# A change to a kernel

A Trainium2 kernel in raw Bass. Each change is traced through the code before it is run; then its result is given, and at the end why.

## The inputs

From the reference program:

~~~python
kernel_name = 'mk_adj_ffn_d1_adj_r2_81d2a6'
_drawn_inputs = setup_inputs
def setup_inputs(seed: int=0):
    np.random.seed(seed)
    _w = jnp.asarray
    def _rec_inputs():
        import jax
        import jax.numpy as jnp
        _gk = jax.random.key(seed)
        x = -0.0002928 + 1 * jax.random.normal(jax.random.fold_in(_gk, 1), (2048, 512), jnp.float32)
        _a = jax.random.bernoulli(jax.random.fold_in(_gk, 2), 0.000976562, (2048, 2048))
        _af = _a.astype(jnp.float32)
        adj = _af
        return (x, adj)
    x, adj = _rec_inputs()
    def _L0_gnn_setup():
        import jax, jax.numpy as jnp
        import numpy as np
        import math
        SENT_DIM = 512
        N_SENT = 2048
        key = jax.random.key(seed)
        ks = jax.random.split(key, 8)
        D = SENT_DIM
        s = 1.0 / math.sqrt(D)
        return {'sent_embed': jax.random.normal(ks[0], (N_SENT, D), dtype=jnp.float32), 'adj_tensor': jax.random.randint(ks[1], (N_SENT, N_SENT), 0, 2).astype(jnp.float32), 'W_q': jax.random.uniform(ks[2], (D, D), jnp.float32, -s, s), 'b_q': jax.random.uniform(ks[3], (D,), jnp.float32, -s, s), 'W_k': jax.random.uniform(ks[4], (D, D), jnp.float32, -s, s), 'b_k': jax.random.uniform(ks[5], (D,), jnp.float32, -s, s), 'W_v': jax.random.uniform(ks[6], (D, D), jnp.float32, -s, s), 'b_v': jax.random.uniform(ks[7], (D,), jnp.float32, -s, s)}
    _L0_gnn_all = _L0_gnn_setup()
    _L0_gnn_in = {k: v for k, v in _L0_gnn_all.items() if k in ('W_q', 'b_q', 'W_k', 'b_k', 'W_v', 'b_v')}
    del _L0_gnn_all
    def _L0_ffn_setup():
        import jax, jax.numpy as jnp
        import numpy as np
        B, S, D, E, K, F = (2, 1024, 512, 8, 2, 1024)
        def _swiglu(x, wg, wu, wd):
            return jax.nn.silu(x @ wg) * (x @ wu) @ wd
        key = jax.random.key(seed)
        ks = jax.random.split(key, 9)
        std = 0.02
        return {'X': jax.random.normal(ks[0], (B, S, D), jnp.float32), 'Wr': jax.random.normal(ks[1], (D, E), jnp.float32) * std, 'Wg_s': jax.random.normal(ks[2], (D, F), jnp.float32) * std, 'Wu_s': jax.random.normal(ks[3], (D, F), jnp.float32) * std, 'Wd_s': jax.random.normal(ks[4], (F, D), jnp.float32) * std, 'Wg': jax.random.normal(ks[5], (E, D, F), jnp.float32) * std, 'Wu': jax.random.normal(ks[6], (E, D, F), jnp.float32) * std, 'Wd': jax.random.normal(ks[7], (E, F, D), jnp.float32) * std}
    _L0_ffn_all = _L0_ffn_setup()
    _L0_ffn_in = {k: v for k, v in _L0_ffn_all.items() if k in ('Wr', 'Wg_s', 'Wu_s', 'Wd_s', 'Wg', 'Wu', 'Wd')}
    del _L0_ffn_all
    return {'x': x, 'adj': adj, 'L0_gnn_W_q': _L0_gnn_in['W_q'], 'L0_gnn_b_q': _L0_gnn_in['b_q'], 'L0_gnn_W_k': _L0_gnn_in['W_k'], 'L0_gnn_b_k': _L0_gnn_in['b_k'], 'L0_gnn_W_v': _L0_gnn_in['W_v'], 'L0_gnn_b_v': _L0_gnn_in['b_v'], 'L0_ffn_Wr': _L0_ffn_in['Wr'], 'L0_ffn_Wg_s': _L0_ffn_in['Wg_s'], 'L0_ffn_Wu_s': _L0_ffn_in['Wu_s'], 'L0_ffn_Wd_s': _L0_ffn_in['Wd_s'], 'L0_ffn_Wg': _L0_ffn_in['Wg'], 'L0_ffn_Wu': _L0_ffn_in['Wu'], 'L0_ffn_Wd': _L0_ffn_in['Wd']}
def setup_inputs(seed=0):
    import zlib
    import numpy as np
    out = dict(_drawn_inputs(seed))
    spreads = {}
    factors = {'L0_gnn_b_q': 30.586, 'L0_gnn_b_k': 64.0, 'L0_gnn_b_v': 3.156}
    for name, (base, spread) in spreads.items():
        noise = np.random.default_rng([zlib.crc32(name.encode()), seed]).standard_normal(out[name].shape)
        drawn = base * np.exp(spread * noise) if base else spread * noise
        out[name] = jnp.asarray(drawn.astype(out[name].dtype))
    for name, factor in factors.items():
        out[name] = (out[name] * factor).astype(out[name].dtype)
    return out
~~~

## The kernel

This version passes the check below. Parts that the changes do not touch are left out, as marked.

~~~python
from contextlib import ExitStack
import concourse.bass as bass
from concourse import mybir
F32 = mybir.dt.float32
F32R = mybir.dt.float32r
I32 = mybir.dt.int32
U32 = mybir.dt.uint32
ALU = mybir.AluOpType
ACT = mybir.ActivationFunctionType
AX = mybir.AxisListType.X
P = 128
LN_EPS = 1e-5
MASKED = -10000.0
def gnn_moe(nc, x, adj, w_q, b_q, w_k, b_k, w_v, b_v, w_r, wg_s, wu_s, wd_s, wg, wu, wd, out):
    T, D = x.shape
    E, _, F = wg.shape
    NT = T // P
    DC = D // P
    FC = F // P
    KB = T // 512
    SCALE = 1.0 / float(D) ** 0.5
    assert D == 512 and F == 1024 and E == 8 and NT == 16
    BT = 512
    HEAD = 3
    PAD = HEAD + 1
    REGION = T + PAD * P
    TAILS = 34
    FIRST_SHARED = E + 1
    BLOCKS = E + 2
    def tiles(b):
        return HEAD if 1 <= b <= E else BT // P
    def width(b):
        return tiles(b) * P
    def adds(b):
        return sum(tiles(n) for n in range(min(b, E) + 1))
# ... lines 36 to 39 left out
    with ExitStack() as ctx:
        BASE = 16512
        def at(name, offset, shape, dtype=F32):
            return nc.alloc_sbuf_tensor_at(name, shape, dtype, offset=BASE + offset)
        K = 1024
# ... lines 45 to 47 left out
        A = {"h": at("A_h", 128 * K, [P, DC, D], F32R), "l": at("A_l", 136 * K, [P, DC, D], F32R)}
# ... lines 49 to 70 left out
        before = at("before", 196 * K, [P, P])
# ... lines 72 to 79 left out
                for s, o in enumerate(UNIT_AT)]
        up = [{"h": at(f"up{s}_h", o + 16 * K, [P, DC, 512], F32R), "l": at(f"up{s}_l", o + 24 * K, [P, DC, 512], F32R)}
              for s, o in enumerate(UNIT_AT)]
        dn = [{"h": at(f"dn{s}_h", o + 32 * K, [P, 4, D], F32R), "l": at(f"dn{s}_l", o + 40 * K, [P, 4, D], F32R)}
              for s, o in enumerate(UNIT_AT)]
        gate_raw = [at(f"gate{s}_raw", o + 8 * K, [P, DC, 512]) for s, o in enumerate(UNIT_AT)]
        up_raw = [at(f"up{s}_raw", o + 24 * K, [P, DC, 512]) for s, o in enumerate(UNIT_AT)]
        dn_raw = [at(f"dn{s}_raw", o + 40 * K, [P, 4, D]) for s, o in enumerate(UNIT_AT)]
        XQ_AT = [48 * K, 160 * K]
        xq = [{"h": at(f"xq{n}_h", o, [P, DC, BT], F32R), "l": at(f"xq{n}_l", o + 8 * K, [P, DC, BT], F32R)}
              for n, o in enumerate(XQ_AT)]
        xq_raw = [at(f"xq{n}_raw", o + 8 * K, [P, DC, BT]) for n, o in enumerate(XQ_AT)]
        y = [at(f"y{n}", o + 8 * K, [P, 4, D]) for n, o in enumerate(XQ_AT)]
        hT = {"h": at("hT_h", 176 * K, [P, 2, 512], F32R), "l": at("hT_l", 180 * K, [P, 2, 512], F32R)}
        hid = at("hid", 184 * K, [P, 2, 512])
        e_x = at("e_x", 188 * K, [P, 2, D])
# ... lines 96 to 101 stand in the diff
        early_up = at("early_up", 140 * K, [P, DC, 256])
        before_shared = at("before_shared", 112 * K, [P, 4, D])
        PRODUCTS = (("A11", "B11"), ("S1", "T1"), ("S3", "T3"), ("S2", "T2"), ("A12", "B21"), ("S4", "B22"), ("A22", "T4"))
        RIGHT_AT = {"B11": 48 * K, "B22": 56 * K, "T1": 120 * K, "T3": 128 * K, "T2": 136 * K, "B21": 144 * K, "T4": 152 * K}
        right, right_raw = {}, {}
        for name, o in RIGHT_AT.items():
            right[name] = {"h": at(f"{name}_h", o, [P, 2, BT], F32R), "l": at(f"{name}_l", o + 4 * K, [P, 2, BT], F32R)}
            right_raw[name] = at(f"{name}_raw", o + 4 * K, [P, 2, BT])
        right_raw["B12"] = at("B12_raw", 152 * K, [P, 2, BT])
        SETS = 3
        left, left_raw = [], []
        for n, o in enumerate((0, 14 * K, 188 * K)):
            left.append({"h": at(f"left{n}_h", o, [P, 7, 2, P], F32R), "l": at(f"left{n}_l", o + 7 * K, [P, 7, 2, P], F32R)})
            whole = at(f"left{n}_raw", o + 7 * K, [P, 7, 2, P])
            left_raw.append({name: whole[:, m, :, :] for m, (name, _) in enumerate(PRODUCTS)})
            left_raw[n]["A21"] = at(f"A21_{n}_raw", 28 * K + n * K, [P, 2, P])[:]
# ... lines 118 to 138 left out
        ident = keep("ident", [P, P])
# ... lines 140 to 196 left out
        bank = [ctx.enter_context(nc.psum_tensor(f"bank{n}", [P, 512], F32)) for n in range(8)]
        LAST_O = bank[3]
        sems = {}
        def sem(name):
            if name not in sems:
                sems[name] = ctx.enter_context(nc.semaphore(name))
            return sems[name]
        def wait(eng, name, value):
            if isinstance(value, int) and value <= 0:
                return
            eng.wait_ge(sem(name), value)
# ... lines 208 to 214 left out
        def product(pe, o, lhs, rhs, chunks, first=True, last=True):
            n = 0
            for c in chunks:
                for a, b in PASSES:
                    n += 1
                    mm = pe.matmul(o, lhs(a, c), rhs(b, c), start=first and n == 1,
                                   stop=last and n == 3 * len(chunks))
            return mm
# ... lines 223 to 225 left out
        def units(b):
            g = min(b, FIRST_SHARED)
            return 2 * g, 2 * g + 1
        LAST_UNIT = 2 * FIRST_SHARED + 1
        PIECES = 6
        def pieces_in(b, c):
            if b > FIRST_SHARED:
                return []
            if b == 0:
                plan = [(0, k) for k in range(2, PIECES)] + [(1, k) for k in range(PIECES)] + [(2, k) for k in range(PIECES)]
                ends = [2, 3, 6, 9, 12, 14, 16, 16]
                return plan[ends[c - 1] if c > 0 else 0:ends[c]]
            if c < 2:
                return []
            u = units(b)[1] + (c - 2) // 3
            return [(u, 2 * ((c - 2) % 3)), (u, 2 * ((c - 2) % 3) + 1)] if u <= LAST_UNIT else []
        def prepared_in(b, c):
# ... lines 243 to 250 stand in the diff
            return FC * sum(tiles(n) for n in range(b)) + c * tiles(b)
        def downs_to(n):
            return downs(n // FC, n % FC + 1) if n >= 0 else 0
        PAIR_N = FC * BLOCKS
        PAIR_W = PIECES * (LAST_UNIT + 1)
        PAIR_X = prepared(BLOCKS - 1)
# ... lines 257 to 263 stand in the diff
        RANKED = 13
        WARM = 14
        SETUP = {name: n + 1 for n, name in enumerate((
            "idle", "ident_zeros", "before", "ones", "neg_half", "base", "region",
            "iota8", "tail_no", "tok", "owner_zeros", "owner_fill", "ident", "triangle", "zero"))}
        CLEARS = 12
        CLEAR = HEAD * P // CLEARS
        @block.sync
        def _(sp):
            def load_x(t):
                sp.dma_start(x_place(t), rows(x, t)).then_inc(sem(f"x_in{t % 4}"), 16)
            sp.dma_start(bqk[:, 0, :], b_q.rearrange("(p c) -> p c", c=DC)).then_inc(sem("in_b"), 16)
            sp.dma_start(bqk[:, 1, :], b_k.rearrange("(p c) -> p c", c=DC)).then_inc(sem("in_b"), 16)
            for c in range(DC):
                for raw, w, name in ((wq_raw, w_q, "wq"), (wk_raw, w_k, "wk")):
                    sp.dma_start(raw[:, c, :], w.rearrange("(p c) n -> p c n", c=DC)[:, c, :]).then_inc(sem(f"in_{name}{c}"), 16)
            load_x(0)
# ... lines 281 to 345 left out
            wait(sp, "xq_l", prepared(0))
# ... lines 347 to 350 left out
            def load_rows(q):
                sp.dma_start(e_x[:, q % 2, :], slots[(q // HEAD) * REGION + q % HEAD * P:(q // HEAD) * REGION + (q % HEAD + 1) * P, :]
                             ).then_inc(sem(f"e_x_in{q % 2}"), 16)
# ... lines 354 to 357 left out
            with sp.Fori(0, E) as e:
                end = sp.value_load(table[0:1, bass.ds(e, 1)], min_val=HEAD * P, max_val=(E - 1) * REGION + T)
                sp.dma_start(slots[bass.ds(end, P), :], pad_row[:]).then_inc(sem("pad_out"), 16)
            sp.wait_ge(sem("pad_out"), 16 * E)
            def load_owners(b):
                r = (b - 1) * REGION
                sp.dma_start(q_owner[:, b % 2, 0:HEAD, :], owners[r:r + HEAD * P, :].rearrange("(k p) w -> p k w", p=P)
                             ).then_inc(sem(f"owner_in{b % 2}"), 16)
            def load_tail(t):
                row = sp.value_load(table[0:1, bass.ds(TAIL_ROW + t - 1, 1)], min_val=0, max_val=E * REGION - P)
                sp.dma_start(tail_x[:], slots[bass.ds(row, P), :]).then_inc(sem("tail_x_in"), 16)
            load_owners(1)
            load_tail(1)
            for b in range(1, E + 1):
                sp.wait_ge(sem("gate"), FC * b + 1)
                load_unit(2 * b + 1)
                wait(sp, "added", 16 * adds(b - 1))
                if b < E:
                    load_owners(b + 1)
                else:
                    load_turned(xq_raw[(b + 1) % 2], b + 1, f"in_x{b + 1}")
                load_unit(2 * b + 2)
                if b == 1:
                    sp.wait_ge(sem("tail_turned"), 1)
# ... lines 382 to 384 left out
                with sp.Fori(first, end) as t:
                    sp.wait_ge(sem("tail_turned"), t + 1)
                    load_tail(t + 2)
            b = FIRST_SHARED
# ... lines 389 to 398 left out
            def load_left(s):
                f = slice(s * P, (s + 1) * P)
                r = left_raw[s % SETS]
                for half in range(2):
                    c = slice(2 * half, 2 * half + 2)
# ... lines 404 to 407 left out
            wait(sp, "added", 16 * adds(E))
# ... lines 409 to 435 left out
        def _(pool):
            pool.memset(idle[:], 0.0).then_inc(sem("setup"), 1)
            pool.memset(ident[:], 0.0).then_inc(sem("setup"), 1)
# ... lines 439 to 454 left out
            pool.affine_select(out=ident[:], in_=ident[:], compare_op=ALU.not_equal, fill=1.0, base=0,
# ... lines 456 to 506 left out
            def add(b, k):
                at_ = tok[:, k, 0:1] if b == 0 else q_owner[:, b % 2, k, 1:2].bitcast(I32)
                n = adds(b - 1) + k if b > 0 else k
                pool.wait_ge(sem("y_done"), n + 1)
                pool.indirect_dma_start(acc, bass.IndirectOffsetOnAxis(ap=at_, axis=0), y[b % 2][:, k, :], None,
                                        compute_op=ALU.add).then_inc(sem("added"), 16)
                pool.wait_ge(sem("added"), 16 * (n + 1))
# ... lines 514 to 535 left out
        def _(pe):
# ... lines 537 to 540 left out
            def c2_part(o):
                pe.wait_ge(sem("bias_parts"), DC + o + 1)
                pe.wait_ge(sem("wq_l"), o + 1)
                mm = product(pe, bank[2][:], lambda a, o: bk[a][:, o, :], lambda b, o: wq[b][:, o, :], range(o, o + 1),
                             first=o == 0, last=o == DC - 1)
                if o == DC - 1:
                    mm.then_inc(sem("bias_ps"), 1)
            def A_part(o):
                pe.wait_ge(sem("wq_l"), o + 1)
                pe.wait_ge(sem("wk_l"), o + 1)
                for c in range(DC):
                    mm = product(pe, bank[4 + c][:], lambda a, o: wq[a][:, o, c * P:(c + 1) * P],
                                 lambda b, o: wk[b][:, o, :], range(o, o + 1), first=o == 0, last=o == DC - 1)
                    if o == DC - 1:
                        mm.then_inc(sem("A_ps"), 1)
# ... lines 556 to 562 left out
            def turn_values(c):
                for o in range(DC):
                    mm = pe.transpose(bank[c][:, o * P:(o + 1) * P], wv_raw[:, o, c * P:(c + 1) * P], ident[:])
                mm.then_inc(sem("wv_turned"), 1)
            def turn_input(t):
                pe.wait_ge(sem("ln1_done"), t + 1)
                wait(pe, "xnT_l", t - 1)
                for c in range(DC):
                    mm = pe.transpose(bank[t % 2][:, c * P:(c + 1) * P], xn[:, t % 2, c * P:(c + 1) * P], ident[:])
                mm.then_inc(sem("xn_turned"), 1)
# ... lines 573 to 597 left out
            def queries(j, half):
                for c in range(2):
                    m = 2 * half + c
                    mm = product(pe, bank[7][:, c * 256:(c + 1) * 256], lambda a, d: A[a][:, d, m * P:(m + 1) * P],
                                 lambda b, d: xnT[b][:, d, bass.ds(j * 256, 256)], range(DC))
                mm.then_inc(sem("y_ps"), 1)
# ... lines 604 to 607 left out
            def turn(i, b, g):
                pe.wait_ge(sem("exp_done"), i + 1)
                wait(pe, "pT_l", 4 * i + g - 1)
                for c in range(4):
                    k = 4 * g + c
                    mm = pe.transpose(bank[4 + g % 2][:, c * P:(c + 1) * P], sc[:, b, k * P:(k + 1) * P], ident[:])
                mm.then_inc(sem("p_turned"), 1)
# ... lines 615 to 622 left out
            def turn_normalised(i, b):
                wait(pe, "x2_done", i)
                wait(pe, "counts_read", i - 1)
                for c in range(DC):
                    mm = pe.transpose(bank[7][:, c * P:(c + 1) * P], x2row[1 - b][:, c * P:(c + 1) * P], ident[:])
                mm.then_inc(sem("x2_turned"), 1)
            def route_logits(i):
                wait(pe, "x2T_done", i)
                for c in range(DC):
                    mm = pe.matmul(bank[7][:, 0:E], x2T[:, c, :], w_r_sb[:, c, :], start=c == 0, stop=c == DC - 1)
                mm.then_inc(sem("logits"), 1)
# ... lines 634 to 706 left out
            def gate_chunk(b, c):
# ... lines 708 to 710 left out
                if c == 0:
                    wait(pe, "xq_l", prepared(b))
                if b == 0 and c >= 6:
                    wait(pe, "xq_l", prepared(0) + c - 5)
                wait(pe, "silu", n - 1)
# ... lines 716 to 726 left out
            def down_chunk(b, c, tail=None):
                n = FC * b + c
                u = units(b)[c // 4]
                wait(pe, "w_l", PIECES * u + 5 + c % 4 // 2)
                pe.wait_ge(sem("hT_l"), n + 1)
                if c == 0:
                    if 0 < b <= FIRST_SHARED:
                        wait(pe, "y_done", adds(b - 1))
                    if tail is not None:
                        wait(pe, "tail_y", tail)
                    wait(pe, "z_done", 4 * (b - FIRST_SHARED))
                for k in range(tiles(b)):
                    if b == 0 and c == 0 and k == 3:
                        pe.wait_ge(sem("counts_read"), NT)
                    product(pe, bank[4 + k][:], lambda a, _: hT[a][:, c % 2, k * P:(k + 1) * P],
                            lambda a, _: dn[u % 3][a][:, c % 4, :], range(1), first=c == 0, last=c == FC - 1
                            ).then_inc(sem("down"), 1)
            def turn_rows(q, to):
                pe.wait_ge(sem(f"e_x_in{q % 2}"), 16 * (q // 2 + 1))
# ... lines 746 to 757 stand in the diff
                    if b == 0 and c == 0:
                        count_picks(NT - 1)
                    if b == 0 and c == 1:
                        route_logits(NT)
                    if b == 0 and c == 2:
                        count_picks(NT)
# ... lines 764 to 781 stand in the diff
                        down_chunk(b, c - 1, tail)
                down_chunk(b, FC - 1)
            def tail_tile(b, t):
                a0, a1 = units(b)
                def project(w, u, o):
                    return product(pe, bank[o][:], lambda a, d: tail_xT[a][:, d, :], lambda a, d: w[u % 3][a][:, d, :], range(DC))
                def turn_hidden(f):
                    wait(pe, f"tail_hid{f}", t)
                    for c in range(4):
                        mm = pe.transpose(bank[5 + f][:, c * P:(c + 1) * P], hid[:, f, c * P:(c + 1) * P], ident[:])
                    mm.then_inc(sem(f"tail_hid_turned{f}"), 1)
                def down(f, chunks):
                    wait(pe, f"tail_hT_l{f}", t)
                    return product(pe, bank[4][:], lambda a, c: hT[a][:, f, c * P:(c + 1) * P],
# ... lines 796 to 803 stand in the diff
                wait(pe, "y_done", adds(b))
                turn_hidden(0)
                project(up, a1, 3).then_inc(sem("tail_up1"), 1)
                wait(pe, "tail_y", t)
# ... lines 808 to 814 stand in the diff
                u = units(FIRST_SHARED)[c // 4]
                pe.wait_ge(sem("hT_l"), PAIR_N + m + 1)
                if m == 0:
                    pe.wait_ge(sem("z_done"), 4)
                for k in range(4):
                    if m == FC:
                        pe.wait_ge(sem("combined"), 7 * (FC - 1) + (1, 5, 6, 7)[k])
                    product(pe, bank[(4 if m < FC else 0) + k][:], lambda a, _: hT[a][:, m % 2, k * P:(k + 1) * P],
                            lambda a, _: dn[u % 3][a][:, c % 4, :], range(1), first=c == 0, last=c == FC - 1
                            ).then_inc(sem("down"), 1)
            def pair_product(f, n):
                b = PRODUCTS[n][1]
                pe.wait_ge(sem("w_l"), PAIR_W + 2 * f + (1 if n < 4 else 2))
                if f == 0:
                    pe.wait_ge(sem("xq_l"), PAIR_X + n + 1)
                product(pe, bank[(7 * f + n) % 4][:], lambda h, d: left[f % SETS][h][:, n, d, :],
                        lambda h, d: right[b][h][:, d, :], range(2)).then_inc(sem("products"), 1)
            def pair_chunk(f):
                if f == 0:
                    pe.wait_ge(sem("silu"), PAIR_N)
# ... lines 835 to 867 left out
        def _(act):
            def copy(o, i, scale=None):
                return act.activation(o, i, ACT.Copy) if scale is None else act.activation(o, i, ACT.Copy, scale=scale)
            for c in range(DC):
                act.wait_ge(sem(f"in_wq{c}"), 16)
                copy(wq["h"][:, c, :], wq_raw[:, c, :]).then_inc(sem("wq_h"), 1)
                act.wait_ge(sem(f"in_wk{c}"), 16)
                copy(wk["h"][:, c, :], wk_raw[:, c, :]).then_inc(sem("wk_h"), 1)
# ... lines 876 to 878 left out
            def A_chunk(c):
                act.wait_ge(sem("A_ps"), c + 1)
                copy(A["h"][:, c, :], bank[4 + c][:]).then_inc(sem("A_h"), 1)
            def inputs(t):
                act.wait_ge(sem("xn_turned"), t + 1)
                copy(xnT["h"][:, :, t * P:(t + 1) * P], bank[t % 2][:].rearrange("p (c q) -> p c q", c=DC)).then_inc(sem("xnT_h"), 1)
            def values(t):
# ... lines 886 to 888 left out
                copy(v["h"][:, t, :], bank[2 + t % 2][:]).then_inc(sem("v_h"), 1)
# ... lines 890 to 896 left out
            def values_turned(c):
                act.wait_ge(sem("wk_l"), DC)
                act.wait_ge(sem("wv_turned"), c + 1)
                copy(wvT["h"][:, c, :], bank[c][:]).then_inc(sem("wvT_h"), 1)
# ... lines 901 to 912 left out
            def first_pieces(m, n):
                for k in range(m, n):
# ... lines 915 to 917 left out
                    if k < 2:
                        copy(xq[0]["h"][:, 2 * k:2 * k + 2, :], early_x[:, 2 * k:2 * k + 2, :]).then_inc(sem("xq_h"), 1)
                    elif k == 2:
                        act.wait_ge(sem("in_early_gate"), 16)
                        copy(gate[0]["h"][:, :, 0:256], early_gate[:]).then_inc(sem("w_h"), 1)
                    else:
                        act.wait_ge(sem("in_early_up"), 16)
                        copy(up[0]["h"][:, :, 0:256], early_up[:]).then_inc(sem("w_h"), 1)
            def queries(n, half):
                act.wait_ge(sem("yT_f"), n + 1)
                copy(yT["h"][:, 2 * half:2 * half + 2, :], y_f[:]).then_inc(sem("yT_h"), 1)
# ... lines 929 to 932 left out
            def group(i, g):
# ... lines 934 to 937 left out
                copy(pT["h"][:, g % 2, :], bank[4 + g % 2][:]).then_inc(sem("pT_h"), 1)
            def keep_turned(i):
                wait(act, "x2_turned", i)
                wait(act, "logits", i - 1)
                wait(act, "x2t_out", 16 * (i - 1))
                copy(x2T[:], bank[7][:].rearrange("p (c q) -> p c q", c=DC)).then_inc(sem("x2T_done"), 1)
# ... lines 944 to 997 left out
            def piece(u, k):
# ... lines 999 to 1007 left out
                else:
                    wait(act, f"in_dn{u % 3}", 16 * (u // 3 + 1))
                    o, i = dn[s]["h"][:, d:d + 2, :], dn_raw[s][:, d:d + 2, :]
                copy(o, i).then_inc(sem("w_h"), 1)
            def gate_unit(n):
                b, c = n // FC, n % FC
                w = width(b)
                act.wait_ge(sem("gate"), n + 1)
                wait(act, "hT_l", n - 1)
                act.activation(hid[:, c % 2, 0:w], bank[c % 2][:, 0:w], ACT.Silu).then_inc(sem("silu"), 1)
            def hidden(n):
                b, c = n // FC, n % FC
                w = width(b)
                act.wait_ge(sem("hid"), n + 1)
                wait(act, "down", downs_to(n - 2))
                copy(hT["h"][:, c % 2, 0:w], hid[:, c % 2, 0:w]).then_inc(sem("hT_h"), 1)
            def next_tokens(b, k, c):
# ... lines 1025 to 1033 stand in the diff
                        act.dma_start(e_x[:, q % 2, :], slots[r:r + P, :]).then_inc(sem(f"e_x_in{q % 2}"), 16)
                else:
                    act.wait_ge(sem(f"in_x{b + 1}"), 64)
# ... lines 1037 to 1043 stand in the diff
                for k in range(tiles(b)):
                    wait(act, "down", downs(b, FC - 1) + k + 1)
                    copy(y[b % 2][:, k, :], bank[4 + k][:], scale=q_owner[:, b % 2, k, 0:1] if b > 0 else None
                         ).then_inc(sem("y_done"), 1)
            def expert_block(b):
                for c in range(FC):
                    n = FC * b + c
                    todo = pieces_in(b, c)
                    gate_unit(n)
                    if b == 1 and c == 0:
                        results(0)
                    if b == 0 and c == 1:
                        router_exp(NT)
                    for u, k in todo[:1]:
                        piece(u, k)
                    if b == 0 and c == 0:
                        keep_turned(NT)
                    hidden(n)
                    if b == 0 and c == 1:
                        pick_exp(NT)
                    k = prepared_in(b, c)
                    if k is not None:
                        next_tokens(b, k, c)
                    if b == FIRST_SHARED and 4 <= c < FC - 1:
# ... lines 1068 to 1074 stand in the diff
                    for u, k in todo[1:]:
                        piece(u, k)
            def pair_right(m, n):
                for k in range(m, n):
                    name = PRODUCTS[k][1]
                    act.wait_ge(sem(f"in_x{E + 2}"), 128)
                    act.wait_ge(sem(f"in_x{E + 3}"), 128)
                    act.wait_ge(sem("summed"), 4)
                    copy(right[name]["h"][:], right_raw[name][:]).then_inc(sem("xq_h"), 1)
            def pair_left(s):
                act.wait_ge(sem(f"in_gate{s % SETS}"), set_in(s))
                act.wait_ge(sem(f"in_up{s % SETS}"), set_in(s))
                act.wait_ge(sem("summed"), 4 + 4 * (s + 1))
                for m, n in LEFT_PARTS:
                    copy(left[s % SETS]["h"][:, m:n, :, :], left_raw[s % SETS]["all"][:, m:n, :, :]).then_inc(sem("w_h"), 1)
            def pair_hidden(m):
                o = hid[:, m % 2, :] if m < FC else hid_2[:, m - FC, :]
                act.wait_ge(sem("hid"), PAIR_N + (2 * m + 1 if m < FC else 2 * FC))
                act.wait_ge(sem("down"), PAIR_DOWN + 4 * (m - 1) if m > 1 else downs(BLOCKS - 1, FC - 1 + m))
                copy(hT["h"][:, m % 2, :], o).then_inc(sem("hT_h"), 1)
            def pair_chunk(f):
                act.wait_ge(sem("products"), 7 * f + 1)
                wait(act, "combined", 7 * (f - 1) + 5)
                copy(p1[:], bank[7 * f % 4][:]).then_inc(sem("first_kept"), 1)
                if f > 0:
                    pair_hidden(f - 1)
                if f + 1 < FC:
                    pair_left(f + 1)
                act.wait_ge(sem("combined"), 7 * f + 5)
                act.activation(gate_1[:], gate_1[:], ACT.Silu).then_inc(sem("silu"), 1)
                act.wait_ge(sem("combined"), 7 * f + 6)
                act.activation(gate_2[:], gate_2[:], ACT.Silu).then_inc(sem("silu"), 1)
            def tail_tile(t):
                for f in range(2):
                    wait(act, f"tail_gate{f}", t)
                    act.activation(hid[:, f, :], bank[f][:], ACT.Silu).then_inc(sem(f"tail_silu{f}"), 1)
# ... lines 1111 to 1116 stand in the diff
                copy(tail_y[:], bank[4][:], scale=tail_owner[:, 0:1]).then_inc(sem("tail_y"), 1)
            for b in range(BLOCKS):
                expert_block(b)
                if 1 <= b <= E:
                    results(b)
                    if b == 1:
                        act.wait_ge(sem("table"), 1)
                    first = act.value_load(table[0:1, TAIL_FROM + b - 1:TAIL_FROM + b], min_val=1, max_val=TAILS - 1)
                    end = act.value_load(table[0:1, TAIL_FROM + b:TAIL_FROM + b + 1], min_val=2, max_val=TAILS - 1)
                    with act.Fori(first, end) as t:
                        tail_tile(t)
            for f in range(FC):
                pair_chunk(f)
            for m in range(FC - 1, 2 * FC):
                pair_hidden(m)
        @block.vector
        def _(dve):
            def minus(o, a, b):
                return dve.tensor_tensor(o, a, b.bitcast(F32), ALU.subtract)
# ... lines 1136 to 1162 left out
            for c in range(DC):
                for w, raw, name in ((wq, wq_raw, "wq"), (wk, wk_raw, "wk")):
                    dve.wait_ge(sem(f"{name}_h"), c + 1)
                    minus(w["l"][:, c, :], raw[:, c, :], w["h"][:, c, :]).then_inc(sem(f"{name}_l"), 1)
# ... lines 1167 to 1169 left out
            def A_chunk(c):
                dve.wait_ge(sem("A_h"), c + 1)
                minus(A["l"][:, c, :], bank[4 + c][:], A["h"][:, c, :]).then_inc(sem("A_done"), 1)
            def inputs(t):
                dve.wait_ge(sem("xnT_h"), t + 1)
                part = slice(t * P, (t + 1) * P)
                minus(xnT["l"][:, :, part], bank[t % 2][:].rearrange("p (c q) -> p c q", c=DC),
                      xnT["h"][:, :, part]).then_inc(sem("xnT_l"), 1)
            def values(t):
# ... lines 1179 to 1181 left out
                minus(v["l"][:, t, :], bank[2 + t % 2][:], v["h"][:, t, :]).then_inc(sem("v_l"), 1)
            def values_turned(c):
                dve.wait_ge(sem("wvT_h"), c + 1)
                minus(wvT["l"][:, c, :], bank[c][:], wvT["h"][:, c, :]).then_inc(sem("wvT_l"), 1)
# ... lines 1186 to 1204 left out
            for c in range(DC):
                dve.tensor_tensor_reduce(out=diag[:], in0=bank[4][:, c * P:(c + 1) * P], in1=ident[:], scale=1.0, scalar=0.0,
# ... lines 1207 to 1210 left out
            def scaled_queries(n, half):
# ... lines 1212 to 1214 left out
                for c in range(2):
                    m = 2 * half + c
                    ins = dve.tensor_scalar(y_f[:, c, :], bank[7][:, c * 256:(c + 1) * 256], c1[:, m:m + 1], SCALE,
                                            ALU.add, ALU.mult)
                ins.then_inc(sem("yT_f"), 1)
            def first_pieces(m, n):
                for k in range(m, n):
                    if k < 2:
                        dve.wait_ge(sem("xq_h"), k + 1)
                        minus(xq[0]["l"][:, 2 * k:2 * k + 2, :], early_x[:, 2 * k:2 * k + 2, :],
                              xq[0]["h"][:, 2 * k:2 * k + 2, :]).then_inc(sem("xq_l"), 1)
                    elif k == 2:
                        dve.wait_ge(sem("w_h"), 1)
                        minus(gate[0]["l"][:, :, 0:256], early_gate[:], gate[0]["h"][:, :, 0:256]).then_inc(sem("w_l"), 1)
                    else:
                        dve.wait_ge(sem("w_h"), 2)
                        minus(up[0]["l"][:, :, 0:256], early_up[:], up[0]["h"][:, :, 0:256]).then_inc(sem("w_l"), 1)
# ... lines 1232 to 1234 left out
            def queries_low(n, half):
                dve.wait_ge(sem("yT_h"), n + 1)
                minus(yT["l"][:, 2 * half:2 * half + 2, :], y_f[:], yT["h"][:, 2 * half:2 * half + 2, :]).then_inc(sem("yT_l"), 1)
# ... lines 1238 to 1245 left out
            def fill_zeros(i, b, n):
                part = sc[:, b, n * 512:(n + 1) * 512]
                dve.wait_ge(sem("scored"), 4 * i + n + 1)
                wait(dve, "filled", 4 * i + n)
                dve.tensor_scalar(fill[:], part, 0.0, MASKED, ALU.is_equal, ALU.mult).then_inc(sem("zeros"), 1)
# ... lines 1251 to 1253 left out
                dve.tensor_tensor_reduce(out=part, in0=part, in1=fill[:], scale=1.0, scalar=-3.0e38, op0=ALU.add,
# ... lines 1255 to 1259 left out
            def group(i, g):
                n = 4 * i + g
                dve.wait_ge(sem("pT_h"), n + 1)
                minus(pT["l"][:, g % 2, :], bank[4 + g % 2][:], pT["h"][:, g % 2, :]).then_inc(sem("pT_l"), 1)
# ... lines 1264 to 1280 left out
            def row_normalised(i, b):
                wait(dve, "x2_turned", i - 2)
# ... lines 1283 to 1289 left out
            def then_route(i, ins):
                steps[0] += 1
                ins.then_inc(sem("routing"), 1)
# ... lines 1293 to 1413 left out
            def piece(u, k):
# ... lines 1415 to 1418 left out
                if k < 4:
                    w, raw = (up[s], up_raw[s]) if k % 2 else (gate[s], gate_raw[s])
                    ins = minus(w["l"][:, :, f:f + 256], raw[:, :, f:f + 256], w["h"][:, :, f:f + 256])
                else:
                    ins = minus(dn[s]["l"][:, d:d + 2, :], dn_raw[s][:, d:d + 2, :], dn[s]["h"][:, d:d + 2, :])
                ins.then_inc(sem("w_l"), 1)
            def gated(n):
                b, c = n // FC, n % FC
                w = width(b)
                dve.wait_ge(sem("silu"), n + 1)
                dve.wait_ge(sem("up"), n + 1)
                dve.tensor_tensor(hid[:, c % 2, 0:w], bank[2 + c % 2][:, 0:w], hid[:, c % 2, 0:w], ALU.mult).then_inc(sem("hid"), 1)
            def hidden(n):
                b, c = n // FC, n % FC
                w = width(b)
                dve.wait_ge(sem("hT_h"), n + 1)
                minus(hT["l"][:, c % 2, 0:w], hid[:, c % 2, 0:w], hT["h"][:, c % 2, 0:w]).then_inc(sem("hT_l"), 1)
            def next_tokens(b, k, c):
# ... lines 1437 to 1452 stand in the diff
                    wait(dve, "down", downs(b, FC - 1) + k + 1)
                    dve.tensor_tensor(y[b % 2][:, k, :], bank[4 + k][:], before_shared[:, k, :], ALU.add
                                      ).then_inc(sem("z_done"), 1)
            def pair_results(n):
                dve.wait_ge(sem("before_in"), 32)
                for k in range(4):
                    dve.wait_ge(sem("down"), PAIR_DOWN + 4 * FC * (n + 1) - 4 + k + 1)
                    dve.tensor_tensor(z[:, n, k, :], bank[(0 if n else 4) + k][:], z[:, n, k, :], ALU.add
                                      ).then_inc(sem("z_done"), 1)
            def right_sums():
                x_ = right_raw
                dve.wait_ge(sem(f"in_x{E + 2}"), 128)
                dve.wait_ge(sem(f"in_x{E + 3}"), 128)
                dve.tensor_tensor(x_["T1"][:], x_["B12"][:], x_["B11"][:], ALU.subtract).then_inc(sem("summed"), 1)
                dve.tensor_tensor(x_["T3"][:], x_["B22"][:], x_["B12"][:], ALU.subtract).then_inc(sem("summed"), 1)
                dve.wait_ge(sem("summed"), 1)
# ... lines 1469 to 1481 left out
            def pair_right(m, n):
                for k in range(m, n):
                    name = PRODUCTS[k][1]
                    dve.wait_ge(sem("xq_h"), PAIR_X + k + 1)
                    minus(right[name]["l"][:], right_raw[name][:], right[name]["h"][:]).then_inc(sem("xq_l"), 1)
            def pair_left(s, part):
                m, n = LEFT_PARTS[part]
                dve.wait_ge(sem("w_h"), PAIR_W + 2 * s + part + 1)
                minus(left[s % SETS]["l"][:, m:n, :, :], left_raw[s % SETS]["all"][:, m:n, :, :],
                      left[s % SETS]["h"][:, m:n, :, :]).then_inc(sem("w_l"), 1)
            def pair_hidden(m):
                o = hid[:, m % 2, :] if m < FC else hid_2[:, m - FC, :]
                dve.wait_ge(sem("hT_h"), PAIR_N + m + 1)
                minus(hT["l"][:, m % 2, :], o, hT["h"][:, m % 2, :]).then_inc(sem("hT_l"), 1)
            def pair_chunk(f):
# ... lines 1497 to 1514 left out
                dve.wait_ge(sem("silu"), PAIR_N + 2 * f + 1)
                wait(dve, "hT_h", PAIR_N + f - 1)
                dve.tensor_tensor(hid[:, f % 2, :], up_1[:], gate_1[:], ALU.mult).then_inc(sem("hid"), 1)
                dve.wait_ge(sem("silu"), PAIR_N + 2 * f + 2)
# ... lines 1519 to 1525 left out
            def then(ins):
                chain[0] += 1
                ins.then_inc(sem("placing"), 1)
                dve.wait_ge(sem("placing"), chain[0])
            def count_tails():
                then(dve.tensor_tensor(taken[:], base[:], region[:], ALU.subtract))
                then(dve.tensor_scalar(pad_from[:], taken[:], float(HEAD * P), None, ALU.max))
                then(dve.tensor_tensor(pad_from[:], pad_from[:], region[:], ALU.add))
                then(dve.tensor_copy(table[:, PAD_FROM:PAD_FROM + E], pad_from[:]))
                then(dve.tensor_scalar(over_f[:], taken[:], float(P - 1 - HEAD * P), float(P), ALU.add, ALU.max))
# ... lines 1536 to 1539 left out
                then(dve.tensor_scalar(tail_row[:], tail_no[:], float(P), float((HEAD - 1) * P), ALU.mult, ALU.add))
                then(dve.tensor_scalar(last_row[:], tails_f[:, E - 1:E], float(P), float((E - 1) * REGION + (HEAD - 1) * P),
# ... lines 1542 to 1551 left out
                then(dve.tensor_scalar(tail_row[:], tail_row[:], last_row[:, 0:1], None, ALU.min))
                then(dve.tensor_copy(table[:, TAIL_FROM:TAIL_FROM + E + 1], tail_from[:]))
                then(dve.tensor_copy(table[:, TAIL_ROW:TAIL_ROW + TAILS], tail_row[:]))
                dve.tensor_copy(tail_from[:, 0:1], tail_from[:, 0:1]).then_inc(sem("table"), 1)
            def expert_block(b):
                for c in range(FC):
                    n = FC * b + c
                    todo = pieces_in(b, c)
                    if b == 0 and c == 1:
                        logits(NT)
                    gated(n)
                    if b == 0 and c == 1:
                        picks(NT)
                    for u, k in todo[:1]:
                        piece(u, k)
                    hidden(n)
                    if b == 0 and c == 1:
# ... lines 1569 to 1578 stand in the diff
                    if b == FIRST_SHARED and c == 3:
                        right_sums()
                    if b == FIRST_SHARED and 4 <= c < FC - 1:
                        pair_right(*((0, 2), (2, 5), (5, 7))[c - 4])
                    if b == FIRST_SHARED and c == FC - 2:
                        left_sums(0)
                    if b == FIRST_SHARED and c == FC - 1:
                        pair_left(0, 0)
                        pair_left(0, 1)
                        left_sums(1)
                    if b == 0 and c == 2:
                        count_tails()
                    if b == 0 and c == 3:
                        place_tails(0, 3)
                    if b == 0 and c == 4:
                        place_tails(3, 5)
                    if b == 0 and c == 5:
# ... lines 1596 to 1601 stand in the diff
                    dve.tensor_tensor(hid[:, f, :], bank[2 + f][:], hid[:, f, :], ALU.mult).then_inc(sem(f"tail_hid{f}"), 1)
                    wait(dve, f"tail_hT_h{f}", t)
                    minus(hT["l"][:, f, :], bank[5 + f][:], hT["h"][:, f, :]).then_inc(sem(f"tail_hT_l{f}"), 1)
                tail_tokens(t + 1)
            for b in range(BLOCKS):
                expert_block(b)
                if 1 <= b <= E:
                    if b == 1:
                        dve.wait_ge(sem("table"), 1)
                    first = dve.value_load(table[0:1, TAIL_FROM + b - 1:TAIL_FROM + b], min_val=1, max_val=TAILS - 1)
                    end = dve.value_load(table[0:1, TAIL_FROM + b:TAIL_FROM + b + 1], min_val=2, max_val=TAILS - 1)
                    with dve.Fori(first, end) as t:
                        tail_tile(t)
            results(FIRST_SHARED)
            for f in range(FC):
                pair_chunk(f)
# ... lines 1618 to 1644 left out
~~~

## The check

Each version is built for the chip and then run in the instruction-level simulator with its race detector on. The run must end, and the outputs must be finite and agree with the reference within bounds. A version can fail by a data race, a semaphore race, a deadlock, NaN or inf, wrong values, a read of memory that it has not written, or a refusal by the build. The simulator fills memory that was never written with NaN and refuses most reads of bytes that still belong to an earlier tile.

## Change 1, to the kernel above

~~~diff
--- before.py
+++ after.py
@@ -96,6 +96,7 @@
         tail_xT = {"h": at("tail_xT_h", 192 * K, [P, DC, P], F32R), "l": at("tail_xT_l", 194 * K, [P, DC, P], F32R)}
         tail_x = at("tail_x", 196 * K, [P, D])
         tail_y = at("tail_y", 198 * K, [P, D])
+        tail_raw = at("tail_raw", 200 * K, [P, DC, P])
         pad_row = tail_y
         early_x = at("early_x", 128 * K, [P, DC, BT])
         early_gate = at("early_gate", 136 * K, [P, DC, 256])
@@ -243,8 +244,20 @@
             if b == 0:
                 return c - 5 if c >= 5 else None
             if b + 1 < FIRST_SHARED:
-                return {3: 0, 5: 1, 7: 2}.get(c)
+                return ({4: 0, 6: 1, 7: 2} if b == 1 else {1: 0, 2: 1, 7: 2}).get(c)
             return {5: 0, 6: 1}.get(c) if b + 1 < BLOCKS else None
+        SQUARES = [(i, a) for i in range(4) for a in range(4)]
+        def turned_in(b, c):
+            if b == 1 and c >= 2:
+                return (c - 2) // 2, SQUARES[c % 2 * 8:][:8]
+            if 1 < b < E:
+                if c < 2:
+                    return c, SQUARES
+                if 3 <= c <= 6:
+                    return 2, SQUARES[4 * (c - 3):4 * (c - 2)]
+            return 2, []
+        def tail_turned_in(b, c):
+            return SQUARES if b == 1 and c == 1 else []
         def prepared(b):
             return 2 + HEAD * min(b, E) + 2 * max(b - E, 0)
         def downs(b, c):
@@ -257,7 +270,6 @@
         PAIR_DOWN = downs(BLOCKS, 0)
         def set_in(s):
             return 16 * len(range(s % SETS, LAST_UNIT + 1, 3)) + 32 * (s // SETS + 1)
-        TAIL_IN = 6
         def x_place(t):
             return (x_late if t % 4 > 1 else x_t)[:, t % 2, :]
         ROUTER = 14
@@ -746,12 +758,7 @@
                 wait(pe, "xq_l", prepared(0) + q)
                 for c in range(DC):
                     mm = pe.transpose(bank[to][:, c * P:(c + 1) * P], e_x[:, q % 2, c * P:(c + 1) * P], ident[:])
-                mm.then_inc(sem("rows_turned"), 1)
-            def turn_tail(t):
-                pe.wait_ge(sem("tail_x_in"), 16 * t)
-                for c in range(DC):
-                    mm = pe.transpose(bank[7][:, c * P:(c + 1) * P], tail_x[:, c * P:(c + 1) * P], ident[:])
-                mm.then_inc(sem("tail_turned"), 1)
+                mm.then_inc(sem("x2_turned"), 1)
             def expert_block(b, tail=None):
                 for c in range(FC):
                     gate_chunk(b, c)
@@ -764,18 +771,9 @@
                     up_chunk(b, c)
                     if b == 0 and c == 0:
                         turn_normalised(NT, 0)
-                    k = prepared_in(b, c)
-                    if k is not None and b + 1 < FIRST_SHARED:
-                        if tail is not None and k == 0:
-                            wait(pe, "tail_xT_l", tail)
-                        if b == 0:
-                            wait(pe, "silu", c)
-                        if b == 1 and c > TAIL_IN:
-                            pe.wait_ge(sem("tail_xT_l"), 1)
-                        turn_rows(HEAD * b + k, (c + 1) % 2 if b == 0 else 7)
-                    if b == 1 and c == TAIL_IN:
-                        wait(pe, "xq_l", prepared(1) + 2)
-                        turn_tail(1)
+                    if b == 0 and c >= 5:
+                        wait(pe, "silu", c)
+                        turn_rows(c - 5, (c + 1) % 2)
                     if b == 0 and c == 2:
                         down_chunk(b, 0)
                     if c > 0 and (b > 0 or c > 1):
@@ -796,8 +794,6 @@
                                    lambda a, c: dn[(a0, a1)[f] % 3][a][:, c, :], chunks,
                                    first=f == 0 and chunks[0] == 0, last=f == 1 and chunks[-1] == 3)
                 wait(pe, "tail_xT_l", t)
-                if b < E:
-                    wait(pe, "xq_l", prepared(b + 1))
                 project(gate, a0, 0).then_inc(sem("tail_gate0"), 1)
                 project(up, a0, 2).then_inc(sem("tail_up0"), 1)
                 project(gate, a1, 1).then_inc(sem("tail_gate1"), 1)
@@ -808,7 +804,6 @@
                 down(0, range(0, 2))
                 turn_hidden(1)
                 down(0, range(2, 4))
-                turn_tail(t + 1)
                 down(1, range(0, 4)).then_inc(sem("tail_down"), 1)
             def pair_down(m):
                 c = m % FC
@@ -1025,9 +1020,13 @@
                 o = xq[(b + 1) % 2]["h"]
                 if b + 1 < FIRST_SHARED:
                     q = HEAD * b + k
-                    act.wait_ge(sem("rows_turned"), q + 1)
-                    copy(o[:, :, k * P:(k + 1) * P], bank[(c + 1) % 2 if b == 0 else 7][:].rearrange("p (c q) -> p c q", c=DC)
-                         ).then_inc(sem("xq_h"), 1)
+                    part = slice(k * P, (k + 1) * P)
+                    if b == 0:
+                        act.wait_ge(sem("x2_turned"), NT + q + 1)
+                        copy(o[:, :, part], bank[(c + 1) % 2][:].rearrange("p (c q) -> p c q", c=DC)).then_inc(sem("xq_h"), 1)
+                    else:
+                        act.wait_ge(sem("rows_turned"), q + 1 - HEAD)
+                        copy(o[:, :, part], xq_raw[(b + 1) % 2][:, :, part]).then_inc(sem("xq_h"), 1)
                     q += 2
                     if q < HEAD * E:
                         r = (q // HEAD) * REGION + q % HEAD * P
@@ -1037,7 +1036,7 @@
                     copy(o[:, 2 * k:2 * k + 2, :], xq_raw[(b + 1) % 2][:, 2 * k:2 * k + 2, :]).then_inc(sem("xq_h"), 1)
             def tail_tokens(t):
                 wait(act, "tail_turned", t)
-                copy(tail_xT["h"][:], bank[7][:].rearrange("p (c q) -> p c q", c=DC)).then_inc(sem("tail_xT_h"), 1)
+                copy(tail_xT["h"][:], tail_raw[:]).then_inc(sem("tail_xT_h"), 1)
             def results(b):
                 if b > 0:
                     wait(act, f"owner_in{b % 2}", 16 * ((b + 1) // 2))
@@ -1068,7 +1067,7 @@
                         pair_right(*((0, 2), (2, 5), (5, 7))[c - 4])
                     if b == FIRST_SHARED and c == FC - 1:
                         pair_left(0)
-                    if b == 1 and c == TAIL_IN:
+                    if b == 1 and c == 2:
                         act.wait_ge(sem("x1_out"), 16 * NT)
                         act.wait_ge(sem("x2t_out"), 16 * NT)
                         tail_tokens(1)
@@ -1111,6 +1110,7 @@
                 for f in range(2):
                     wait(act, f"tail_hid_turned{f}", t)
                     copy(hT["h"][:, f, :], bank[5 + f][:]).then_inc(sem(f"tail_hT_h{f}"), 1)
+                wait(act, "tail_up1", t)
                 tail_tokens(t + 1)
                 wait(act, "tail_down", t)
                 act.wait_ge(sem("tail_owner_in"), 16 * t)
@@ -1437,16 +1437,36 @@
                 o = xq[(b + 1) % 2]
                 wait(dve, "xq_h", (prepared(b) if b + 1 >= FIRST_SHARED else prepared(0) + HEAD * b) + k + 1)
                 if b + 1 < FIRST_SHARED:
-                    wait(dve, "added", 16 * adds(b - 1) if b > 0 else 0)
                     part = slice(k * P, (k + 1) * P)
-                    minus(o["l"][:, :, part], bank[(c + 1) % 2 if b == 0 else 7][:].rearrange("p (c q) -> p c q", c=DC),
-                          o["h"][:, :, part]).then_inc(sem("xq_l"), 1)
+                    raw = (bank[(c + 1) % 2][:].rearrange("p (c q) -> p c q", c=DC) if b == 0
+                           else xq_raw[(b + 1) % 2][:, :, part])
+                    minus(o["l"][:, :, part], raw, o["h"][:, :, part]).then_inc(sem("xq_l"), 1)
                 else:
                     part = slice(2 * k, 2 * k + 2)
                     minus(o["l"][:, part, :], xq_raw[(b + 1) % 2][:, part, :], o["h"][:, part, :]).then_inc(sem("xq_l"), 1)
+            def turn_square(o, rows_, i, a):
+                return dve.transpose(o[32 * a:32 * a + 32, :, 32 * i:32 * i + 32],
+                                     rows_[32 * i:32 * i + 32, :].rearrange("p (c f) -> p c f", c=DC)[:, :, 32 * a:32 * a + 32])
+            def turn_rows(b, k, squares):
+                q = HEAD * b + k
+                for i, a in squares:
+                    if (i, a) == SQUARES[0]:
+                        dve.wait_ge(sem(f"e_x_in{q % 2}"), 16 * (q // 2 + 1))
+                        wait(dve, "added", 16 * adds(b - 1))
+                    ins = turn_square(xq_raw[(b + 1) % 2][:, :, k * P:(k + 1) * P], e_x[:, q % 2, :], i, a)
+                    if (i, a) == SQUARES[-1]:
+                        ins.then_inc(sem("rows_turned"), 1)
+            def turn_tail(t, squares):
+                for i, a in squares:
+                    if (i, a) == SQUARES[0]:
+                        wait(dve, "tail_x_in", 16 * t)
+                        wait(dve, "tail_xT_h", t - 1)
+                    ins = turn_square(tail_raw[:], tail_x[:], i, a)
+                    if (i, a) == SQUARES[-1]:
+                        ins.then_inc(sem("tail_turned"), 1)
             def tail_tokens(t):
                 wait(dve, "tail_xT_h", t)
-                minus(tail_xT["l"][:], bank[7][:].rearrange("p (c q) -> p c q", c=DC), tail_xT["h"][:]).then_inc(sem("tail_xT_l"), 1)
+                minus(tail_xT["l"][:], tail_raw[:], tail_xT["h"][:]).then_inc(sem("tail_xT_l"), 1)
             def results(b):
                 dve.wait_ge(sem("before_in"), 16)
                 for k in range(4):
@@ -1569,10 +1589,12 @@
                         pick_weights(NT)
                         take_counts(NT)
                         ranks(NT)
+                    turn_rows(b, *turned_in(b, c))
+                    turn_tail(1, tail_turned_in(b, c))
                     k = prepared_in(b, c)
                     if k is not None:
                         next_tokens(b, k, c)
-                    if b == 1 and c == TAIL_IN:
+                    if b == 1 and c == 2:
                         tail_tokens(1)
                     for u, k in todo[1:]:
                         piece(u, k)
@@ -1596,6 +1618,7 @@
                         place_tails(5, E)
                         write_table()
             def tail_tile(t):
+                turn_tail(t + 1, SQUARES)
                 for f in range(2):
                     wait(dve, f"tail_silu{f}", t)
                     wait(dve, f"tail_up{f}", t)
~~~

### Trace

1. Hunks in order.
- `tail_raw` at 200 K, [P, DC, P] F32, 2 KiB.
- `prepared_in` schedule for blocks 1 to 7, plus new `SQUARES`, `turned_in`, `tail_turned_in`.
- `TAIL_IN` removed.
- PE `turn_rows` increments `x2_turned`; PE `turn_tail` removed.
- PE block body transposes rows only for b=0, c≥5.
- PE tail drops `xq_l >= prepared(b+1)` and `turn_tail(t+1)`.
- Act `next_tokens` reads the bank for b=0, else `xq_raw` after `rows_turned`; act `tail_tokens` reads `tail_raw`, now at block 1 c=2.
- Act tail gains `tail_up1`.
- DVE gets `turn_square`, `turn_rows`, `turn_tail`, calls in the block body and at the head of `tail_tile`.

2. Mapping. Wanted: out[d, c, tok] = row[tok, 128c+d]. `turn_square` writes partitions 32a.., columns 32i.. for all c, from partitions 32i.., columns 128c+32a... Per 32×32 block, out[r, c, s] = in[s, c, r], which is the wanted element. The Trainium skill says DVE transposes 32×32 blocks independently, SBUF to SBUF; both shapes are [32, 4, 32]. All 16 (i, a) pairs cover 128×128×4. The single input makes the different-quadrant rule for two SBUF inputs irrelevant. Whether the builder takes a 3-D strided fp32 transpose is not printed; the data mapping is right if it does.

3. Squares per block. b=1: c=2 gives k=0, `SQUARES[0:8]`; c=3 gives k=0, `[8:16]`; c=4,5 k=1; c=6,7 k=2. b=2..7: c=0 k=0, c=1 k=1, c=3..6 k=2 in fours. b=0, 8, 9 give an empty list. Each k sees `SQUARES[0]` and `SQUARES[-1]` once, so one set of waits and one increment each.

4. `rows_turned` count. First DVE turn is q=3, value 1; act waits q+1-3 = 1. Last q=23, value 21; act waits 21. The only printed incrementer is DVE. For b=0, `x2_turned` stands at NT=16 after `turn_normalised(NT, 0)` at c=0, consistent with `keep_turned(NT)`; q=0,1,2 give 17, 18, 19, and act waits NT+q+1. Older waits on it ask at most 16, and PE alone increments it.

5. Does every turn find its rows loaded? Act loads q+2 after preparing q. Block 0 loads q=2,3,4. Block 1: act c=4 prepares 3 and loads 5; DVE needs 5 at c=6. Act c=6 loads 6, c=7 loads 7. Block 2: DVE c=0 needs 6, waits `e_x_in0` 16·4=64, loads 0,2,4,6: matches. DVE c=1 needs 7. Act c=1 prepares 6 (turned at c=0), loads 8; DVE needs 8 at c=3. Act c=7 prepares 8 after DVE c=6. Block 7 ends at q=23 with no further load. No cycle: act's wait always names a turn that precedes it in DVE's program, and DVE's `xq_h` wait follows its turn.

6. Is e_x overwritten while being read? The load of q+2 follows act's `rows_turned` wait for q, set by the last square of q on a FIFO engine. Block 0 is covered by `x2_turned` on PE's last transpose.

7. `xq_raw[(b+1)%2]` shares bytes with `y` of block b-1 and its `l`. DVE waits `added` 16·adds(b-1) at the first square: b=1 waits 64, b=2 waits 112. `added` at that value means y was copied, and act's y copy waited for the last down matmuls, which follow all gate/up reads on PE. At b=2 c=0 this wait is earlier than before: pool's adds need only `y_done`, which act's `results(1)` gives before its tails. No deadlock. Act writes `h` only after `rows_turned`, so the same chain covers it. DVE's in-place `minus` waits `xq_h`, which also orders the transposes before it.

8. `xq_l` counts: prepared(0)=2, plus three per expert block. PE's `wait(pe, "xq_l", prepared(b))` at c=0 stays. Banks 0/1 in block 0: bank (c+1)%2 is rewritten by gate chunk c+1, which waits `prepared(0)+c-5` at its own c≥6; block 1 chunk 0 waits 5. Good.

9. Removed PE waits. `xq_l >= prepared(b+1)`, `tail_xT_l`, `silu` for b=0 (kept). The first two protected bank 7, which no printed code uses after block 0's routing. Tail projections write banks 0 to 3, whose readers are ordered by `hT_l` of the last down chunk; banks 5, 6 keep `y_done adds(b)`.

10. Tail overwrite of `tail_xT`. Formerly PE's `turn_tail(t+1)` came after the projections, which ordered act's next write. Now act has `wait(act, "tail_up1", t)`, on the last projection that reads `tail_xT`. DVE's low part waits `tail_xT_h` t+1 behind it. Closed.

11. `tail_raw` reuse. `turn_tail(t+1)` waits `tail_xT_h` t, so act has read tile t; DVE's own `minus` of tile t was issued earlier on the FIFO queue, read before write. `tail_tokens(t+1)` reads after `tail_turned` t+1 on act, and after `tail_xT_h` on DVE.

12. Tail deadlock? Tile t=1: DVE waits `tail_x_in` 32. SP loads tail 2 after `tail_turned` 1, the role of its printed wait at b=1 (the load itself is in left-out lines). DVE reached 1 at block 1 c=1, needing `tail_x_in` 16, which SP issues before its block loop. Fori: SP waits t+1, loads t+2; next tile needs exactly that. DVE f=0 and f=1 waits need PE and act in the same order as before; act's new `tail_up1` wait follows `tail_hid_turned1`, which PE issues after that projection. It closes.

13. SP `load_tail(t+2)` overwrites `tail_x` after `tail_turned` t+1, now the last DVE read. Good.

14. Placement at 200 K to 202 K. Printed neighbours: `tail_y` ends at 200 K; left set 2 spans 188 K to 202 K. A left set 2 load also covers 195 K to 196 K, part of `tail_xT["l"]`, written by the final DVE `minus`, the last reader of `tail_raw`; whatever orders the load against that write also orders it here. The lines naming early-phase buffers and the `keep` start are left out. The question is whether something with an outstanding store sits at 200 K, since DVE writes there at block 1 c=1 before act's `x1_out`/`x2t_out` waits. It cannot be settled from printed lines; the persistent area must avoid left set 2 anyway, so a live constant there is unlikely.

15. `tail_tokens(1)` moved from c=6 to c=2: act still waits `x1_out` and `x2t_out`, both issued for earlier tiles. Act c=2 needs `tail_turned` 1 from DVE c=1.

16. Weighing: all counts, the reuse of `xq_raw` and the tail pipeline close. The riskiest access is the DVE write into `xq_raw[(b+1)%2]` over y, closed by `wait(dve, "added", 16 * adds(b - 1))`; the residue is the unseen owner of 200 K and acceptance of the 3-D transpose. The forecast is a pass.

Verdict before the run: it passes the check (chance of passing: 77 in 100).

### Result

The version failed with a data race.

~~~text
RaceCondition: Single-core race (core 0)
WRITE(tail_raw_134) without proper synchronization with prior op READ(tail_raw_134) which is DVE instruction #1169, but this WRITE is only synchronized with DVE instructions through #1167.
Prior Instruction I-11408 : DVE TensorTensor wait:S[tail_xT_h]>=R[DVE_tmp_11375] out=[dt.float32r@tail_xT_l_131_set:[[512, 128], [1, 512]]] in=[dt.float32@tail_raw_134_set:[[512, 128], [1, 512]], dt.float32@tail_xT_h_130_set:[[512, 128], [1, 512]]] op=AluOpType.subtract  update:S[tail_xT_l]++1
Current Instruction I-11381 : DVE StreamTranspose wait:S[tail_xT_h]>=R[DVE_DVE___fori_11370_i_snap_11373] out=[dt.float32@tail_raw_134_set:[[512, 32], [128, 4], [1, 32]]] in=[dt.float32@tail_x_132_set:[[512, 32], [128, 4], [1, 32]]] 
Prior Instruction Traceback:
  File
~~~

## Trying a fix

The message names two DVE instructions on `tail_raw`: the prior READ, #1169, is the `minus` in `tail_tokens`, and the WRITE is a transpose in `turn_tail`. The write is synchronized with DVE only through #1167; the traceback is cut. At a tile's end DVE issues the `tail_hid1` product, the `tail_hT_l1` subtraction and this `minus`, which fits #1167 to #1169. The added `wait(dve, "tail_xT_h", t - 1)` reaches the product through `tail_hid_turned1` and act's copy, but not the two subtractions. Step 11 took DVE queue order as enough. The repair must wait for the `minus` itself, whose completion raises `tail_xT_l`; that `minus` waited for act's copy, so the one wait covers both readers. `turn_rows` needs nothing: its `added` wait follows PE's reads, which waited for `xq_l`.

~~~diff
--- before.py
+++ after.py
@@ -1461,5 +1461,5 @@
                     if (i, a) == SQUARES[0]:
                         wait(dve, "tail_x_in", 16 * t)
-                        wait(dve, "tail_xT_h", t - 1)
+                        wait(dve, "tail_xT_l", t - 1)
                     ins = turn_square(tail_raw[:], tail_x[:], i, a)
                     if (i, a) == SQUARES[-1]:
~~~

Before `turn_tail(t + 1)` writes, `tail_xT_l` must reach t, so both reads of tile t are complete. The first call asks for 0 and is skipped. The awaited increment stands earlier in DVE's own program, so no cycle arises, and later increments follow the wait. No count or space changes. The remaining risk is a second fault that this one hid, likely in later blocks or around the bytes from 200 K, whose other owners are left out. A pass is likely. Chance of passing: 83 in 100.

The patched version passed the check.

The run confirms that the order through `tail_xT_l` closes the reported race and that no further fault shows in the check; the patched version was not run on a chip. The patch cures the fault and adds no order beyond what the rewrite needs. The printed code shows no other place to mend.

## Why change 1 failed

The rule comes from the message: queue order on DVE does not count as completion, so a rewrite must be ordered behind the last reader's end, by an explicit drain or by a wait for an increment that comes when that reader ends or after it, directly or through other engines, also across the back edge of the `Fori` loop.

Before the change PE rewrote the raw tile in bank 7, after its own `wait(pe, "tail_xT_l", t)` at the head of the tail tile. That wait ordered the rewrite behind the DVE reader.

Whether a chip is harmed is unclear. The Trainium skill's VectorE page measures stale read-after-write between unsynchronised DVE instructions and says that an unheld instruction starts early, but the measurement is not one of write-after-read.

The trace in hindsight. Step 11 went wrong. It closed the reuse with "DVE's own `minus` of tile t was issued earlier on the FIFO queue, read before write". FIFO issue was taken as completion, without naming an increment that the subtract makes and the transpose awaits. The printed code shows the gap: the subtract's own `.then_inc(sem("tail_xT_l"), 1)` was awaited by PE and by no printed DVE line.

Moving the transpose to DVE left the needed wait on PE, where it no longer orders the writer. Step 9 listed waits that went with bank 7 but did not ask which wait ordered the new writer after the DVE reader. It was also wrong to say that no printed code uses bank 7 after block 0's routing: `down_chunk` writes `bank[4 + k]` with k = 3 in block 0 and in the shared blocks, and `pair_down` writes it too. That slip did not cause this failure. Step 16 carried the error on when it said that the tail pipeline closes. The patched version passed, so the doubts that step 16 kept, the owner of 200 K and the 3-D transpose, were not what failed.

To carry over. When a producer moves onto the engine that also reads the buffer, check that each rewrite waits for an increment ordered after the completion of its last same-engine reader, or has an explicit drain between that reader and itself, across the loop's back edge too. The reader's own semaphore will do, and so will a chain through other engines that starts from it, as with `added` in `turn_rows`. An increment that this reader itself waited for is not enough.
